# A change to a kernel

A Trainium2 kernel in raw Bass. Each change is traced through the code before it is run; then its result is given, and at the end why.

## The inputs

From the reference program:

~~~python
kernel_name = 'mk_audio_tower_d1_tok_audfeat768_r4_405c2b'
~~~

The reference program's inputs, by name, type and shape:

~~~text
x: float32 [4, 1024, 192]
L0_tok_w_dw: float32 [192, 1, 7]
L0_tok_b_dw: float32 [192]
L0_tok_w_pw: float32 [192, 192, 1]
L0_tok_b_pw: float32 [192]
L0_tok_gamma: float32 [192]
L0_tok_beta: float32 [192]
L0_attn_Wq: float32 [192, 192]
L0_attn_Wk: float32 [192, 192]
L0_attn_Wv: float32 [192, 192]
L0_attn_Wo: float32 [192, 192]
L0_ffn_Wg: float32 [192, 8]
L0_ffn_bg: float32 [8]
L0_ffn_W1: float32 [8, 192, 768]
L0_ffn_b1: float32 [8, 768]
L0_ffn_W2: float32 [8, 768, 192]
L0_ffn_b2: float32 [8, 192]
L0_ffn_Wv: float32 [192]
L0_ffn_bv: float32 []
L0_ffn_Wm: float32 [192]
L0_ffn_bm: float32 []
L0_ffn_Wo: float32 [2, 192]
L0_ffn_bo: float32 [192]
L0_ffn_bk_scale: float32 []
~~~

## The kernel

This version passes the check below. Parts that the changes do not touch are left out, as marked.

~~~python
from contextlib import ExitStack
import concourse.bass as bass
from concourse import mybir
P = 128
F32 = mybir.dt.float32
I32 = mybir.dt.int32
BF16 = mybir.dt.bfloat16
ALU = mybir.AluOpType
ACT = mybir.ActivationFunctionType
AX = mybir.AxisListType.X
B, S, D = 4, 1024, 192
DC = D // 2
TAPS = 7
HALO = TAPS // 2
N = S // 2
NT = N // P
TT = B * NT
NC = D // 2 + 1
NS = D // 2 - 1
HEADS, HD = 12, 16
QUAD = 32
HG = HEADS // 4
PARTS = 3
Q_PART = (0, 0, 0, 1, 1, 1, 2, 2)
K_PART = (0, 1, 2, 0, 1, 2, 0, 1)
STACK_LOADS = len(Q_PART) + 3
PAIRS = HEADS // 2
E, HID = 8, 768
HC = HID // P
SLOT_TILES = TT + E - 1
KEEP = int(N * (1.0 - 0.6))
LCH = 32
CH = N // LCH
GR = 4
SL = LCH // GR
LEVELS = CH.bit_length() - 1
GROUP_SCALE = 2.0 ** -7
ROW = D + 2
EPS_LN = 1e-5
EPS_ATTN = 2e-12
V_MAX, CLAMP = 3.0, 10.0
MAGIC = float(0x5F3759DF)
RSQRT_ROUNDS = 3
class Steps:
    def __init__(self, eng, sem):
        self.eng, self.sem, self.count = eng, sem, 0
    def mark(self, ins):
        ins.then_inc(self.sem, 1)
        self.count += 1
        return ins
    def settle(self, but=0):
        self.eng.wait_ge(self.sem, self.count - but)
    def then(self, ins):
        self.mark(ins)
        self.settle()
def ahead(eng, sem, value):
    if not (isinstance(value, int) and value <= 0):
        eng.wait_ge(sem, value)
def build(nc, t):
    with ExitStack() as ctx:
        def sb(name, shape, dt=F32):
            return ctx.enter_context(nc.sbuf_tensor(name, shape, dt))
        def sem(name):
            return ctx.enter_context(nc.semaphore(name))
        ring = [ctx.enter_context(nc.psum_tensor(f"ring{i}", [P, 2, 512], F32)) for i in range(2)]
        att = [ctx.enter_context(nc.psum_tensor(f"att{i}", [P, 512], F32)) for i in range(HG)]
        misc = ctx.enter_context(nc.psum_tensor("misc", [P, 512], F32))
        ring4 = [r[:, :, :].rearrange("p a (b n) -> p (a b) n", b=2) for r in ring]
# ... lines 69 to 78 left out
        ident = sb("ident", [P, P])
# ... lines 80 to 92 left out
        sin_n = w2[:, NT * N:2 * NT * N].rearrange("p (i n) -> p i n", n=N)
        at = 2 * NT * N
        xin = w2[0:DC, at:at + 2 * (S + 2 * HALO)].rearrange("p (c n) -> p c n", c=2)
        at += 2 * (S + 2 * HALO)
        assert at <= E * HC * D
        w1b_area = sb("w1b", [P, E * HID])
        w1b = w1b_area[0:DC + 1, :]
        stacks = w1b_area[:].bitcast(BF16).rearrange("p (s h n) -> p s h n", s=2, h=HEADS)
        q_stack, k_stack = stacks[:, 0, :, :], stacks[:, 1, :, :]
        idle = sb("idle", [P, 2 * P], BF16)
        wvrow = sb("wvrow", [P, D])
        bvcol = sb("bvcol", [P, 1])
        wof = sb("wof", [DC, D])
        scale3 = sb("scale3", [DC, 1])
        wide = sb("wide", [P, 2 * S])
        conv = wide[0:DC, :].rearrange("p (c n) -> p c n", c=2)
        pooled = sb("pooled", [DC, 2, N])
        gh = sb("gh", [P, NT, D])
        y = sb("y", [P, NT, D])
        taps = y[:].rearrange("p t d -> p (t d)")[0:DC, 0:TAPS * DC].rearrange("p (k c) -> p k c", k=TAPS)
        xn = sb("xn", [P, NT, D])
        xnT = sb("xnT", [DC + 1, 2, N])
        x2T = sb("x2T", [DC + 1, 2, N])
        q_area = sb("q_area", [DC + 1, 2 * HID])
        k_area = sb("k_area", [DC + 1, 2 * HID])
# ... lines 118 to 128 left out
        h_all = sb("h_all", [P, TT, D])
        x2_all = sb("x2_all", [P, TT, ROW])
# ... lines 131 to 152 left out
        token_row = sb("token_row", [P, TT])
        xs = [probs[:, ROW * i:ROW * i + ROW] for i in range(2)]
        at = 2 * ROW
# ... lines 156 to 173 left out
        gp = sb("gp", [P, GR, 4, 4])
        lm = [sb(f"lm{i}", [P, 4, 4]) for i in range(2)]
        size = sb("size", [P, 4])
        start = sb("start", [P, GR, 2, 2])
        sw = sb("sw", [P, 2, GR, 2, 2])
        xp = sb("xp", [P, 2, SL + 1, GR, 4])
        xx = sb("xx", [P, 2, SL + 1, GR])
        fa = sb("fa", [P, 2, SL, GR])
        fb = sb("fb", [P, 6, SL, GR])
        gg = sb("gg", [B * CH, 2, LCH])
        mask_l = sb("mask_l", [B * CH, LCH])
        f3 = wide[0:DC, 0:B * N]
        scan_tab = xn[:].rearrange("p t d -> p (t d)")[:, 0:LEVELS * P + LEVELS * 16 + B * CH + P]
        shift = [scan_tab[:, P * i:P * i + P] for i in range(LEVELS)]
        unit = [scan_tab[:, LEVELS * P + 16 * i:LEVELS * P + 16 * i + 16] for i in range(LEVELS)]
        flip = scan_tab[:, LEVELS * (P + 16):LEVELS * (P + 16) + B * CH]
        both_ways = scan_tab[0:B * CH, LEVELS * (P + 16) + B * CH:]
        def dram(name, shape, dt=F32):
            return nc.dram_tensor(name, shape, dt, kind="Internal").ap()
        part_dram = [dram(f"{n}_parts", (PARTS, HD, HEADS, N), BF16) for n in "qk"]
        xs_dram = dram("tokens_by_expert", (SLOT_TILES * P, ROW))
        ffn_dram = dram("ffn_by_token", (B * N + SLOT_TILES * P, D + 1))
        v_lanes = ffn_dram[0:B * N, D:D + 1].rearrange("(c l) one -> c (l one)", l=LCH)
        sc_dram = dram("scores_linear", (B * N,))
        s_x = sem("x_loaded")
# ... lines 199 to 239 left out
        dve_step, pool_step = sem("dve_step"), sem("pool_step")
# ... lines 241 to 243 left out
        lg_done = sem("logits_done")
# ... lines 245 to 248 left out
        mask_ready, mt_done, mt_copied = sem("mask_ready"), sem("mask_transposed"), sem("mask_t_copied")
        s_mask = sem("mask_in_lanes")
        st_done, st_copied = sem("scores_transposed"), sem("score_t_copied")
        s_sc_out, s_sc_in = sem("scores_stored"), sem("scores_spread")
# ... lines 253 to 256 left out
        s_meta, target_ready = sem("meta_loaded"), sem("targets_ready")
        dn_done, ys_copied = sem("down_done"), sem("expert_out_copied")
        w1_fetched = sem("w1_fetched")
        ys_ready, vc_ready = sem("expert_out_weighted"), sem("v_col_ready")
        s_ys = [sem(f"expert_out_stored{i}") for i in range(2)]
        s_ffn = [sem(f"ffn_loaded{b}") for b in range(B)]
        h_added = sem("ffn_added")
        s_scan, s_lane = sem("scan_tables_loaded"), sem("lanes_loaded")
        lanes_turned = sem("lanes_in_both_directions")
        lm_ready, lm_shifted = sem("lane_products_ready"), sem("lane_products_shifted")
        start_done = sem("lane_starts_done")
        frac_ready, flip_done = sem("fraction_ready"), sem("backward_fraction_flipped")
        feat_ready, s_f3, f3_ones = sem("features_ready"), sem("features_spread"), sem("f3_ones")
        ft_done, out_ready = sem("feature_rows_done"), sem("output_ready")
        block = ctx.enter_context(nc.Block())
        CONV = [(wdw, "w_dw"), (vec2, "vec2"), (ident, "ident")]
        FRONT = [(wpw, "w_pw"), (dft_c, "dft_c"), (cos_n, "cos_n"), (sin_n, "sin_n")]
        ATTN = [(gamma, "gamma"), (beta, "beta"), (wq, "wq"), (wk, "wk"), (wv, "wv"),
                (tri, "tri"), (pick, "pick"), (steps, "steps"), (ones, "ones"), (epscol, "epscol")]
        MOE = [(tri_strict, "tri_strict"), (rev, "rev"), (thr, "thr"), (tidx, "tidx"), (wgm, "wgm"),
               (wvrow, "wvrow"), (bvcol, "bvcol"), (wof, "wof"), (scale3, "scale3"), (token_row, "token_row")]
        TILE_PAIRS = (SLOT_TILES - 1) // 2
        LAST_PAIR = TILE_PAIRS - 1
        assert SLOT_TILES % 2 == 1
        FIRST_SCATTERS = TT // 2 + TT // 4
        WARM_PROJECT, WARM_EXPERTS, WARM_FEATURES = 100, 32, 18
        POOL_BATCHES = B - 1
        def order(front, project, attend):
            front(0)
            project(0)
            front(1)
            attend(0)
            project(1)
            for b in range(1, B):
                if b + 1 < B:
                    front(b + 1)
                attend(b)
                if b + 1 < B:
                    project(b + 1)
        @block.sync
        def _(sp):
            def load(dst, name, s):
                sp.dma_start(dst if isinstance(dst, bass.AP) else dst[:], t[name]).then_inc(s, 16)
            def load_x(b):
                if b > 0:
                    sp.wait_ge(tap_sums_done, 1)
                    sp.wait_ge(conv_done, 2 * b)
                sp.dma_start(xin[:, :, HALO:HALO + S], t["x"][b]).then_inc(s_x, 16)
# ... lines 305 to 313 left out
            for q in range(4):
                sp.dma_start(wo[QUAD * q:QUAD * q + HD, :, :], t["wo"][q]).then_inc(s_wo, 16)
            def front(b):
                if 0 < b < B - 1:
                    load_x(b + 1)
            def project(b):
                def store_parts(dram_, parts, ready, out):
                    for i in range(PARTS):
                        sp.wait_ge(ready[i], b + 1)
                        if b > 0 and i == 0:
                            sp.wait_ge(s_stack, 16 * STACK_LOADS * b)
                        for o in range(2):
                            sp.dma_start(dram_[i, :, 6 * o:6 * o + 6, :].rearrange("d h n -> d (h n)"),
                                         parts[i][:, o, :]).then_inc(out, 16)
# ... lines 328 to 340 left out
            def attend(b):
                pass
# ... lines 343 to 351 left out
            for rows in (slice(0, DC), slice(DC, DC + 1)):
                sp.dma_start(w1b[rows, :], t["w1b"][rows, :]).then_inc(s_w1b, 16)
            sp.wait_ge(wo_done, B)
            sp.dma_start(b2, t["b2"].to_broadcast([P, E * D])).then_inc(s_w2, 16)
            sp.wait_ge(xt_done, B)
            load(scan_tab, "scan_tab", s_scan)
# ... lines 358 to 361 left out
            sp.wait_ge(pw_done, 2 * B)
            sp.dma_start(wide[:], sc_dram[None, :].to_broadcast([P, B * N])).then_inc(s_sc_in, 16)
            sp.wait_ge(s_scatter[0], 16 * FIRST_SCATTERS)
            sp.wait_ge(s_scatter[1], 16 * (TT - FIRST_SCATTERS))
            def load_slots(i, slot):
                sp.dma_start(xs[slot], xs_dram[bass.ds(i * P, P), :]).then_inc(s_xs[slot], 16)
            def load_pair(i):
                for value, slot in ((2 * i, 1), (2 * i + 1, 0)):
                    ahead(sp, xst_done, value)
                    load_slots(value + 1, slot)
            load_slots(0, 0)
            sp.dma_start(meta[:], xs_dram[:, D:ROW].rearrange("(t p) k -> p t k", p=P)).then_inc(s_meta, 16)
            load_pair(0)
            with sp.Fori(1, TILE_PAIRS) as i:
                load_pair(i)
            sp.wait_ge(mt_copied, 1)
            sp.dma_start(mask_l[:], mask_t[:]).then_inc(s_mask, 16)
            sp.wait_ge(s_ys[0], 16 * (TILE_PAIRS + 1))
            sp.wait_ge(s_ys[1], 16 * TILE_PAIRS)
            sp.dma_start(v_raw[0:B * CH, :], v_lanes, allow_slow_non_contiguous=True).then_inc(s_lane, 16)
            sp.wait_ge(t2_done, B)
            for b in range(B):
                sp.dma_start(x2_all[:, NT * b:NT * b + NT, 0:D],
                             ffn_dram[N * b:N * b + N, 0:D].rearrange("(n p) d -> p n d", p=P)
                             ).then_inc(s_ffn[b], 16)
            sp.wait_ge(feat_ready, 1)
            sp.wait_ge(f3_ones, 1)
            for k in range(2):
                sp.dma_start(f3[k:k + 1, :], gg[:, k, :]).then_inc(s_f3, 16)
            for b in range(B):
                sp.wait_ge(out_ready, b + 1)
                sp.dma_start(t["out"][N * b:N * b + N, :].rearrange("(n p) d -> p n d", p=P),
                             h_all[:, NT * b:NT * b + NT, :]).then_inc(s_out, 16)
            sp.wait_ge(s_out, 16 * B)
        @block.gpsimd
        def _(pool):
            nc.gpsimd.memset(idle[:], 0.0).then_inc(idle_zeroed, 1)
            nc.gpsimd.memset(xin[:, :, 0:HALO], 0.0).then_inc(pool_step, 1)
            nc.gpsimd.memset(xin[:, :, HALO + S:], 0.0).then_inc(zeroed, 1)
            nc.gpsimd.memset(wo[:], 0.0).then_inc(zeroed, 1)
            nc.gpsimd.memset(va[:], 0.0).then_inc(pool_step, 1)
            pool.wait_ge(pool_step, 2)
            nc.gpsimd.memset(va[:, :, :, HD:HD + 1], 1.0).then_inc(zeroed, 1)
            def front(b):
                pass
            def project(b):
                pass
            def attend(b):
                if b == 0:
                    pool.wait_ge(s_wa, 16 * len(ATTN))
                for n in range(24 if b < POOL_BATCHES else 0):
                    pool.wait_ge(sq_done, 24 * b + n + 1)
                    diag = prob[:, n % 4, :, 0:P]
                    nc.gpsimd.tensor_tensor(diag, diag, tri[:, None, :].to_broadcast([P, 2, P]),
                                            ALU.mult).then_inc(p_ready, 1)
            order(front, project, attend)
            pool.wait_ge(s_fill, 16)
            pool.wait_ge(x2_ready, B)
            pool.wait_ge(pos_ready, 1)
            for i in range(TT):
                nc.gpsimd.indirect_dma_start(xs_dram, bass.IndirectOffsetOnAxis(pos_i[:, i:i + 1], 0),
                                             x2_all[:, i, :], None).then_inc(s_scatter[i // FIRST_SCATTERS], 16)
            pool.wait_ge(mask_ready, 1)
            nc.gpsimd.memset(f3, 0.0).then_inc(pool_step, 1)
            pool.wait_ge(pool_step, 3)
            nc.gpsimd.memset(f3[0:3, :], 1.0).then_inc(f3_ones, 1)
            def store_slots(i, slot):
                pool.wait_ge(target_ready, i + 1)
                pool.wait_ge(vc_ready, i + 1)
                nc.gpsimd.indirect_dma_start(ffn_dram, bass.IndirectOffsetOnAxis(target[slot][:], 0),
                                             ys[slot], None).then_inc(s_ys[slot], 16)
            for i in range(SLOT_TILES):
                store_slots(i, i % 2)
            for b in range(B):
                pool.wait_ge(s_ffn[b], 16)
                hb = h_all[:, NT * b:NT * b + NT, :]
                nc.gpsimd.tensor_tensor(hb, hb, x2_all[:, NT * b:NT * b + NT, 0:D], ALU.add
                                        ).then_inc(h_added, 1)
        @block.scalar
        def _(act):
            def front(b):
                for half in range(2):
                    act.wait_ge(col_done, 2 * b + half + 1)
                    if b > 0:
                        act.wait_ge(row_done, b)
                    nc.scalar.activation(gh[:, 2 * half:2 * half + 2, :], ring[0][:, half, :].rearrange(
                        "p (i n) -> p i n", i=2)[:, :, 0:D], ACT.Copy).then_inc(gh_copied, 1)
                act.wait_ge(row_done, b + 1)
                if b > 0:
                    act.wait_ge(xn_ready, b)
                nc.scalar.activation(y[:, :, 0:NC], ring4[1][:, :, 0:NC], ACT.Copy).then_inc(a_copied, 1)
            def attend(b):
                for n in range(24):
                    j = n // PAIRS
                    act.wait_ge(s_done, 24 * b + n + 1)
                    if n == 0 and b > 0:
                        act.wait_ge(den_spread, 3 * b)
                    if n >= 4 or b > 0:
                        act.wait_ge(av_done, 24 * b + n - 3)
                    w = N - P * j
                    nc.scalar.activation(prob[:, n % 4, :, 0:w], ring[n % 2][:, :, 0:w], ACT.Square,
                                         bias=ones[:, 0:1], scale=0.25).then_inc(sq_done, 1)
# ... lines 464 to 477 left out
            def project(b):
                act.wait_ge(xt_done, b + 1)
                if b > 0:
                    act.wait_ge(v_done, b)
                nc.scalar.activation(xnT[0:DC, :, :], ring[0][0:DC, :, :], ACT.Copy).then_inc(xt_copied, 1)
                if b > 0:
                    sums(b - 1)
                for s, part, ready1, ready2, rest_ready, r, out in (
# ... lines 486 to 488 left out
                    if b > 0:
                        act.wait_ge(out, 16 * 2 * PARTS * b)
                    nc.scalar.activation(part[0][:], ring[r][0:DC, :, :], ACT.Copy).then_inc(ready1, 1)
                    if r == 0:
                        act.wait_ge(v_done, b + 1)
# ... lines 494 to 515 left out
            for c in range(2):
                nc.scalar.activation(xnT[0:DC, c, :], att[c][0:DC, :], ACT.Copy).then_inc(t2_first_copied, 1)
            for b in range(1, B):
                act.wait_ge(t2_done, b + 1)
                if b >= 2:
                    act.wait_ge(lg_done, b - 1)
                nc.scalar.activation((xnT, x2T)[b % 2][0:DC, :, :], ring[b % 2][0:DC, :, :],
                                     ACT.Copy).then_inc(t2_copied, 1)
# ... lines 524 to 526 left out
            def copy_slots(i, slot):
                act.wait_ge(xst_done, i + 1)
                ahead(act, up_done, i - 1)
                nc.scalar.activation(xsT[slot][0:DC, :, :],
                                     att[slot][0:DC, 0:2 * P].rearrange("p (c n) -> p c n", c=2),
                                     ACT.Copy).then_inc(xst_copied, 1)
            def gelu(i, slot):
                act.wait_ge(up_done, i + 1)
                ahead(act, dn_done, i - 1)
                nc.scalar.activation(hT[slot].rearrange("p (a c) n -> p a (c n)", a=2),
                                     ring[slot][:, :, 0:HID // 2], ACT.Gelu_apprx_tanh).then_inc(gelu_done, 1)
            def pair(i, last=False):
                gelu(2 * i + 1, 1)
                copy_slots(2 * i + 2, 0)
                gelu(2 * i + 2, 0)
                if not last:
                    copy_slots(2 * i + 3, 1)
# ... lines 544 to 551 left out
        def _(dve):
# ... lines 553 to 576 left out
            def layernorm(src, dst):
# ... lines 578 to 593 left out
                st.settle()
            def pool(b):
                for half in range(2):
                    dve.wait_ge(pw_done, 2 * b + half + 1)
                    if b > 0:
                        dve.wait_ge(col_done, 2 * b)
# ... lines 600 to 603 left out
                    for o in range(2):
                        st.settle(but=1 - o)
                        nc.vector.tensor_scalar(pooled[:, o, part], pooled[:, o, part], vec2[:, 1, o:o + 1], 0.0,
                                                ALU.add, ALU.max).then_inc(pool_done, 1)
            def untangle(b):
                dve.wait_ge(a_copied, b + 1)
                sine = ring4[1][:, :, P:P + NS]
                st.then(nc.vector.tensor_tensor(y[:, :, D - 1:NC - 1:-1], y[:, :, 1:NC - 1], sine, ALU.add))
                st.then(nc.vector.tensor_tensor(y[:, :, 1:NC - 1], y[:, :, 1:NC - 1], sine, ALU.subtract))
                nc.vector.tensor_copy(nz[:, 0:1], y[:, 0, 0:1]).then_inc(y_done, 1)
# ... lines 614 to 626 left out
            def front(b):
                pool(b)
                if b == 0:
                    convolve(1, (0,))
                untangle(b)
                normalise(b)
                if b == 0:
                    convolve(1, (1,))
                elif b < B - 1:
                    convolve(b + 1)
# ... lines 637 to 649 left out
            def attend(b):
                if b < POOL_BATCHES:
                    return
                for n in range(24):
                    dve.wait_ge(sq_done, 24 * b + n + 1)
                    diag = prob[:, n % 4, :, 0:P]
                    nc.vector.scalar_tensor_tensor(diag, diag, 1.0, tri[:, None, :].to_broadcast([P, 2, P]),
                                                   ALU.add, ALU.mult).then_inc(p_ready_dve, 1)
            def normalise_again(b):
                layernorm(lambda i: h_all[:, NT * b + i, :], lambda i: x2_all[:, NT * b + i, 0:D])
                nc.vector.tensor_copy(nz[:, 0:1], x2_all[:, NT * b, 0:1]).then_inc(x2_ready, 1)
            def finish(b):
                dve.wait_ge(den_done, b + 1)
# ... lines 663 to 673 left out
                st.then(nc.vector.tensor_tensor(hb, hb, ring4[0][:, :, 0:D], ALU.add))
                nc.vector.tensor_copy(nz[:, 0:1], hb[:, 0, 0:1]).then_inc(attn_added, 1)
                if b != B - 2:
                    normalise_again(b)
# ... lines 678 to 684 left out
            dve.wait_ge(zeroed, 1)
            dve.wait_ge(pool_step, 1)
            convolve(0)
            order(front, project, attend)
            finish(B - 1)
            V = nc.vector
            dve.wait_ge(s_wm, 16 * len(MOE))
            dve.wait_ge(lg_done, B)
            st.then(V.tensor_copy(lg[:], misc[:, 0:16 * TT].rearrange("p (t e) -> p t e", e=16)[:, :, 0:E + 1]))
            le = lg[:, :, 0:E]
            def over(ap):
                return ap[:, :, None].to_broadcast([P, TT, E])
# ... lines 697 to 730 left out
            st.then(V.tensor_reduce(te[:], tiles, AX, ALU.add))
            V.tensor_scalar(te_i[:], te[:], float(E - 1), None, ALU.min).then_inc(te_ready, 1)
            def fetch_w1(i, slot):
                e = dve.value_load(te_i[0:1, bass.ds(i, 1)], min_val=0, max_val=E - 1)
                ahead(dve, up_done, i - 1)
                for k, w in ((0, w1a), (1, w1b)):
                    V.tensor_copy(w1_tile[slot][0:DC + k, k, :], w[0:DC + k, bass.ds(e * HID, HID)]
                                  ).then_inc(w1_fetched, 1)
# ... lines 739 to 744 left out
            dve.wait_ge(st_done, 1)
            V.tensor_copy(score_t[:], misc[0:TT, 256:256 + P]).then_inc(st_copied, 1)
            fetch_w1(0, 0)
            fetch_w1(1, 1)
            st.then(V.memset(qq[:, 0:2, :, :, :], 0.0))
            st.mark(V.memset(qq[:, 1, :, 0, 0:1], 1.0))
            st.mark(V.memset(qq[:, 0, :, 0, 1:2], 1.0))
            st.mark(V.memset(neg_pos[:, 0:1], -GROUP_SCALE))
            st.mark(V.memset(neg_pos[:, 1:2], GROUP_SCALE))
            st.then(V.tensor_scalar(wof[:], wof[:], scale3[:, 0:1], None, ALU.mult))
            dve.wait_ge(s_sc_in, 16)
            for i in range(TT):
                b = i // NT
                if i > 1:
                    st.settle(but=1)
                st.mark(V.tensor_scalar((junk, junk2)[i % 2], wide[:, N * b:N * b + N], score[:, i:i + 1], None,
                                        ALU.is_gt, ALU.add, accum_out=pos[:, i:i + 1]))
            st.settle()
            V.tensor_scalar(mask[:], pos[:], float(KEEP), None, ALU.is_lt).then_inc(mask_ready, 1)
            dve.wait_ge(mt_done, 1)
            V.tensor_copy(mask_t[:], misc[0:TT, 384:384 + P]).then_inc(mt_copied, 1)
            def copy_out(i, slot, pair):
                e = dve.value_load(te_i[0:1, bass.ds(i, 1)], min_val=0, max_val=E - 1)
# ... lines 768 to 779 left out
            def copy_pair(i):
                fetch_w1(2 * i + 2, 0)
                copy_out(2 * i, 0, i)
                fetch_w1(2 * i + 3, 1)
                copy_out(2 * i + 1, 1, i)
# ... lines 785 to 811 left out
            def times(dst, later, earlier):
                st.then(V.tensor_tensor(gp[:], later[:, :, None, :].to_broadcast([P, 4, 4, 4]),
                                        earlier.rearrange("p k j -> p j k")[:, None, :, :]
                                        .to_broadcast([P, 4, 4, 4]), ALU.mult))
                return V.tensor_reduce(dst, gp[:], AX, ALU.add)
            for g in range(1, GR):
# ... lines 818 to 821 left out
            st.then(V.tensor_scalar(size[:, 3:4].bitcast(I32), size[:, 2:3].bitcast(I32), -0.5, MAGIC,
                                    ALU.mult, ALU.add))
            V.tensor_scalar(lm[0][:], whole, size[:, 3:4], None, ALU.mult).then_inc(lm_ready, 1)
            for i in range(LEVELS):
                dve.wait_ge(lm_ready, i + 1)
                dve.wait_ge(lm_shifted, i + 1)
                shifted = misc[:, 16 * i:16 * i + 16].rearrange("p (k j) -> p k j", j=4)
                times(lm[(i + 1) % 2][:], lm[i % 2][:], shifted).then_inc(lm_ready, 1)
            dve.wait_ge(start_done, 1)
            lane_start = misc[:, 64:68]
            st.mark(V.tensor_copy(start[:, 0, :, :].rearrange("p s c -> p (s c)"), lane_start))
            st.then(V.tensor_tensor(gp[:, 0:GR - 1, :, :], gm[:, 0:GR - 1, :, :],
                                    lane_start[:, None, None, :].to_broadcast([P, GR - 1, 4, 4]), ALU.mult))
            st.then(V.tensor_reduce(start[:, 1:GR, :, :].rearrange("p g s c -> p g (s c)"),
                                    gp[:, 0:GR - 1, :, :], AX, ALU.add))
            st.mark(V.tensor_copy(sw[:, 0, :, 0, :], start[:, :, :, 0]))
            st.mark(V.tensor_scalar(sw[:, 0, :, 1, :], start[:, :, :, 1], -1.0, None, ALU.mult))
            st.mark(V.tensor_copy(sw[:, 1, :, 0, :], start[:, :, :, 1]))
            st.then(V.tensor_copy(sw[:, 1, :, 1, :], start[:, :, :, 0]))
            basis = qq[:, 1:SL + 2, :, :, :].rearrange("p l g c s -> p l (g c s)")
            for k in range(2):
                st.mark(V.tensor_tensor(xp[:, k, :, :, :].rearrange("p l g c -> p l (g c)"), basis,
                                        sw[:, k, :, :, :].rearrange("p g c s -> p (g c s)")[:, None, :]
                                        .to_broadcast([P, SL + 1, GR * 4]), ALU.mult))
# ... lines 846 to 848 left out
            new, old = xx[:, :, 1:SL + 1, :], xx[:, :, 0:SL, :]
            st.mark(V.tensor_tensor(fb[:, 0:2, :, :], new[:, ::-1, :, :], old, ALU.mult))
            st.mark(V.tensor_tensor(fb[:, 2:4, :, :], new, old, ALU.mult))
            st.then(V.tensor_tensor(fb[:, 4:6, :, :], old, old, ALU.mult))
            st.mark(V.tensor_tensor(fb[:, 4, :, :], fb[:, 4, :, :], fb[:, 5, :, :], ALU.add))
            st.mark(V.tensor_tensor(fb[:, 0, :, :], fb[:, 0, :, :], fb[:, 1, :, :], ALU.subtract))
            st.then(V.tensor_tensor(fb[:, 2, :, :], fb[:, 2, :, :], fb[:, 3, :, :], ALU.add))
            st.then(V.reciprocal(fb[:, 5, :, :], fb[:, 4, :, :]))
            st.mark(V.tensor_tensor(fa[:, 0, :, :], fb[:, 0, :, :], fb[:, 5, :, :], ALU.mult))
            V.scalar_tensor_tensor(fa[:, 1, :, :], fb[:, 2, :, :], -1.0, fb[:, 5, :, :], ALU.mult, ALU.mult
                                   ).then_inc(frac_ready, 1)
            dve.wait_ge(flip_done, 1)
            dve.wait_ge(s_mask, 16)
            flipped = misc[0:half, P:P + 2 * LCH].rearrange("p (k l g) -> p k l g", k=2, g=GR)
            cc = fb[0:half, 0:2, :, :]
            st.then(V.tensor_tensor(cc, fa[0:half, :, :, :], flipped[:, :, ::-1, ::-1], ALU.add))
            by_step = lambda ap: ap.rearrange("p g l -> p l g")
            st.mark(V.tensor_tensor(cc[:, 0, :, :], cc[:, 0, :, :], by_step(vv[0:half, :, :, 1]), ALU.subtract))
            st.then(V.tensor_scalar(cc[:, 1, :, :], cc[:, 1, :, :], 1.0, None, ALU.add))
            sq = fb[0:half, 2:4, :, :]
            den, rec = fb[0:half, 4, :, :], fb[0:half, 5, :, :]
            st.then(V.tensor_tensor(sq, cc, cc, ALU.mult))
            st.then(V.tensor_tensor(den, sq[:, 0, :, :], sq[:, 1, :, :], ALU.add))
            st.then(V.reciprocal(rec, den))
            gg4 = gg[:].rearrange("p k (g l) -> p k g l", g=GR)
            st.mark(V.tensor_tensor(gg4[:, 0, :, :], cc[:, 0, :, :].rearrange("p l g -> p g l"),
                                    rec.rearrange("p l g -> p g l"), ALU.mult))
            st.then(V.scalar_tensor_tensor(gg4[:, 1, :, :], cc[:, 1, :, :].rearrange("p l g -> p g l"), -1.0,
                                           rec.rearrange("p l g -> p g l"), ALU.mult, ALU.mult))
            st.then(V.tensor_tensor(gg[:], gg[:], mask_l[:, None, :].to_broadcast([half, 2, LCH]), ALU.mult))
            V.tensor_scalar(gg[:], gg[:], CLAMP, -CLAMP, ALU.min, ALU.max).then_inc(feat_ready, 1)
            for b in range(B):
                dve.wait_ge(ft_done, b + 1)
                dve.wait_ge(h_added, b + 1)
                hb = h_all[:, NT * b:NT * b + NT, :]
                V.tensor_tensor(hb, hb, ring4[b % 2][:, :, 0:D], ALU.add).then_inc(out_ready, 1)
        @block.tensor
        def _(pe):
            def keep_clock(n, bank=att[2]):
                for _ in range(n):
                    nc.tensor.matmul(bank[:, 0:2 * P], idle[:, 0:P], idle[:], start=True, stop=True)
            def pointwise(b):
                if b > 0:
# ... lines 892 to 899 left out
                for half in range(2):
                    if b == 0 and half == 1:
                        pe.wait_ge(tap_sums_copied, 1)
                    pe.wait_ge(conv_done, 2 * b + half + 1)
                    for o in range(2):
                        for c in range(2):
# ... lines 906 to 909 left out
            def transform(b):
                for half in range(2):
                    pe.wait_ge(pool_done, 4 * b + 2 * half + 2)
                    for i in (2 * half, 2 * half + 1):
                        for c in range(2):
# ... lines 915 to 966 left out
                def scores(n):
                    j, pr = divmod(n, PAIRS)
                    if n >= 2:
                        pe.wait_ge(sq_done, 24 * b + n - 1)
                    for h in (2 * pr, 2 * pr + 1):
                        last = nc.tensor.matmul(ring[n % 2][:, h % 2, 0:N - P * j],
                                                k_stack[:, h, P * j:P * j + P], q_stack[:, h, P * j:N],
                                                start=True, stop=True)
                    last.then_inc(s_done, 1)
# ... lines 976 to 1001 left out
            def turn(b):
                pe.wait_ge(x2_ready, b + 1)
                if b == 1:
                    pe.wait_ge(attn_added, B)
                if b >= 3:
                    pe.wait_ge(t2_copied, b - 2)
                for c in range(2):
                    dst = att[c][0:DC, :] if b == 0 else ring[b % 2][0:DC, c, :]
                    for i in range(NT):
                        last = nc.tensor.transpose(dst[:, P * i:P * i + P],
                                                   x2_all[:, NT * b + i, DC * c:DC * c + DC], ident[:])
                last.then_inc(t2_done, 1)
            def logits(b):
                for i in range(NT):
                    at = 16 * (NT * b + i)
                    for c in range(2):
                        last = nc.tensor.matmul(misc[:, at:at + E + 1],
                                                (xnT, x2T)[b % 2][0:DC + c, c, P * i:P * i + P],
                                                wgm[0:DC + c, c, :], start=(c == 0), stop=(c == 1))
                last.then_inc(lg_done, 1)
            def finish(b):
                for g in range(HG):
                    if g == 0:
                        pe.wait_ge(pre_copied, min(b + 2, B))
                    else:
                        keep_clock(5, att[g - 1])
# ... lines 1028 to 1102 left out
            nc.tensor.matmul(att[0][:, 0:P], tri_strict[:], ohf, start=True, stop=True)
            nc.tensor.matmul(att[1][:, 0:P], ones[:], ohf, start=True, stop=True).then_inc(cnt_done, 1)
            pe.wait_ge(sc_ready, 1)
            nc.tensor.transpose(misc[0:TT, 256:256 + P], score[:], ident[:]).then_inc(st_done, 1)
            def turn_slots(i, slot, loads):
                pe.wait_ge(s_xs[slot], 16 * loads)
                ahead(pe, xst_copied, i - 1)
                for c in range(2):
                    last = nc.tensor.transpose(att[slot][0:DC, P * c:P * c + P], xs[slot][:, DC * c:DC * c + DC],
                                               ident[:])
                last.then_inc(xst_done, 1)
            def up(i, slot):
                pe.wait_ge(w1_fetched, 2 * i + 2)
                pe.wait_ge(xst_copied, i + 1)
                ahead(pe, gelu_done, i - 1)
                for c in range(HC):
                    for k in range(2):
                        last = nc.tensor.matmul(ring[slot][:, c // 3, P * (c % 3):P * (c % 3) + P],
                                                w1_tile[slot][0:DC + k, k, P * c:P * c + P],
                                                xsT[slot][0:DC + k, k, :], start=(k == 0), stop=(k == 1))
                last.then_inc(up_done, 1)
            def down(i, slot):
                e = pe.value_load(te_i[0:1, bass.ds(i, 1)], min_val=0, max_val=E - 1)
                pe.wait_ge(gelu_done, i + 1)
                ahead(pe, ys_copied, i)
                for c in range(HC):
                    last = nc.tensor.matmul(att[2][:, 0:D], hT[slot][:, c, :],
                                            w2[:, bass.ds((e * HC + c) * D, D)],
                                            start=(c == 0), stop=(c == HC - 1))
                last.then_inc(dn_done, 1)
            pe.wait_ge(te_ready, 1)
            pe.wait_ge(st_copied, 1)
            pe.wait_ge(s_w2, 32)
            def expert_pair(i, last=False):
                up(2 * i + 1, 1)
                turn_slots(2 * i + 2, 0, i + 2)
                down(2 * i, 0)
                up(2 * i + 2, 0)
                if not last:
                    turn_slots(2 * i + 3, 1, i + 2)
                down(2 * i + 1, 1)
# ... lines 1144 to 1147 left out
            turn_slots(1, 1, 1)
            pe.wait_ge(mask_ready, 1)
            nc.tensor.transpose(misc[0:TT, 384:384 + P], mask[:], ident[:]).then_inc(mt_done, 1)
            expert_pair(0)
            with pe.Fori(1, TILE_PAIRS - 1) as i:
                expert_pair(i)
            expert_pair(LAST_PAIR, last=True)
            down(SLOT_TILES - 1, 0)
            pe.wait_ge(ys_copied, SLOT_TILES)
            pe.wait_ge(s_scan, 16)
            pe.wait_ge(s_lane, 16)
            nc.tensor.matmul(misc[:, 256:256 + LCH], both_ways, v_raw[0:B * CH, :], start=True, stop=True
                             ).then_inc(lanes_turned, 1)
            for i in range(LEVELS):
                pe.wait_ge(lm_ready, i + 1)
                at = misc[:, 16 * i:16 * i + 16]
                nc.tensor.matmul(at, shift[i], lm[i % 2][:].rearrange("p i j -> p (i j)"), start=True, stop=False)
                nc.tensor.matmul(at, ident[:], unit[i], start=False, stop=True).then_inc(lm_shifted, 1)
            pe.wait_ge(lm_ready, LEVELS + 1)
            nc.tensor.matmul(misc[:, 64:68], shift[0], lm[LEVELS % 2][:, :, 0], start=True, stop=False)
            nc.tensor.matmul(misc[:, 64:68], ident[:], unit[0][:, 0:16:4], start=False, stop=True
                             ).then_inc(start_done, 1)
            keep_clock(WARM_FEATURES)
            pe.wait_ge(frac_ready, 1)
            nc.tensor.matmul(misc[0:B * CH, P:P + 2 * LCH], flip, fa[:].rearrange("p k l g -> p (k l g)"),
                             start=True, stop=True).then_inc(flip_done, 1)
            keep_clock(WARM_FEATURES)
            pe.wait_ge(feat_ready, 1)
            keep_clock(WARM_FEATURES)
            pe.wait_ge(s_f3, 32)
            for b in range(B):
                if b >= 2:
                    pe.wait_ge(out_ready, b - 1)
                for i in range(NT):
                    last = nc.tensor.matmul(ring4[b % 2][:, i, 0:D],
                                            f3[:, N * b + P * i:N * b + P * i + P], wof[:],
                                            start=True, stop=True)
                last.then_inc(ft_done, 1)
def layouts(inp, np):
    a = {k: np.asarray(v) for k, v in inp.items()}
    def chunked(w):
        return np.ascontiguousarray(w.reshape(2, DC, -1).transpose(1, 0, 2))
    o = {}
    o["x"] = np.ascontiguousarray(a["x"].reshape(B, S, 2, DC).transpose(0, 3, 2, 1))
    o["w_dw"] = chunked(a["L0_tok_w_dw"][:, 0, :])
    o["vec2"] = np.ascontiguousarray(np.stack([a["L0_tok_b_dw"].reshape(2, DC).T, a["L0_tok_b_pw"].reshape(2, DC).T], 1))
    o["w_pw"] = chunked(a["L0_tok_w_pw"][:, :, 0].T)
    o["gamma"] = np.ascontiguousarray(np.broadcast_to(a["L0_tok_gamma"], (P, D)))
    o["beta"] = np.ascontiguousarray(np.broadcast_to(a["L0_tok_beta"], (P, D)))
    def by_dim(w):
        return w.T.reshape(D, 2, PAIRS, HD).transpose(0, 1, 3, 2).reshape(D, D)
# ... lines 1199 to 1232 left out
    wgm[:DC, :, :E] = chunked(a["L0_ffn_Wg"])
    wgm[:DC, :, E] = a["L0_ffn_Wm"].reshape(2, DC).T
    wgm[DC, 1, :E] = a["L0_ffn_bg"]
    wgm[DC, 1, E] = a["L0_ffn_bm"]
    o["wgm"] = wgm
    w1 = a["L0_ffn_W1"].reshape(E, 2, DC, HID).transpose(1, 2, 0, 3).reshape(2, DC, E * HID)
    o["w1a"] = np.ascontiguousarray(w1[0])
    o["w1b"] = np.concatenate([w1[1], a["L0_ffn_b1"].reshape(1, E * HID)], 0)
    o["w2"] = np.ascontiguousarray(a["L0_ffn_W2"].reshape(E, HC, P, D).transpose(2, 0, 1, 3).reshape(P, -1))
    o["b2"] = np.ascontiguousarray(a["L0_ffn_b2"].reshape(1, -1))
    o["wvrow"] = np.ascontiguousarray(np.broadcast_to(a["L0_ffn_Wv"], (P, D)))
    o["bvcol"] = np.ascontiguousarray(np.broadcast_to(a["L0_ffn_bv"], (P, 1)))
    o["wof"] = np.concatenate([a["L0_ffn_Wo"], a["L0_ffn_bo"][None, :], np.zeros((DC - 3, D), f)], 0)
    o["scale3"] = np.ascontiguousarray(np.broadcast_to(a["L0_ffn_bk_scale"], (DC, 1)))
    return o
def kernel(**inputs):
    import numpy as np
    import concourse.bacc as bacc
    from concourse.bass_utils import run_bass_kernel_spmd as run
    nc = bacc.Bacc("TRN2", target_bir_lowering=False, num_devices=1)
    arrays, t = {}, {}
    for name, a in layouts(inputs, np).items():
        arrays[f"in_{name}"] = a
        t[name] = nc.dram_tensor(f"in_{name}", a.shape, mybir.dt.from_np(a.dtype), kind="ExternalInput").ap()
    t["out"] = nc.dram_tensor("out_0", (B * N, D), F32, kind="ExternalOutput").ap()
    build(nc, t)
    r = run(nc, [arrays], core_ids=[0])
    return r.results[0]["out_0"].reshape(B, N, D)
~~~

## The check

Each version is built for the chip and then run in the instruction-level simulator with its race detector on. The run must end, and the outputs must be finite and agree with the reference within bounds. A version can fail by a data race, a semaphore race, a deadlock, NaN or inf, wrong values, a read of memory that it has not written, or a refusal by the build. The simulator fills memory that was never written with NaN and refuses most reads of bytes that still belong to an earlier tile.

## Change 1, to the kernel above

~~~diff
--- before.py
+++ after.py
@@ -102,8 +102,8 @@
         idle = sb("idle", [P, 2 * P], BF16)
         wvrow = sb("wvrow", [P, D])
         bvcol = sb("bvcol", [P, 1])
-        wof = sb("wof", [DC, D])
-        scale3 = sb("scale3", [DC, 1])
+        scale3 = sb("scale3", [P, 1])
+        onecol = sb("onecol", [P, 1])
         wide = sb("wide", [P, 2 * S])
         conv = wide[0:DC, :].rearrange("p (c n) -> p c n", c=2)
         pooled = sb("pooled", [DC, 2, N])
@@ -182,7 +182,14 @@
         fb = sb("fb", [P, 6, SL, GR])
         gg = sb("gg", [B * CH, 2, LCH])
         mask_l = sb("mask_l", [B * CH, LCH])
-        f3 = wide[0:DC, 0:B * N]
+        wof = wide[:, 0:NT * D]
+        lane_rows = x2T[0:B * CH, 0, 0:2 * P].rearrange("p (k m) -> p k m", k=2)
+        lane_q = x2T[0:B * CH, 0, 2 * P:2 * P + 4]
+        mask_q = x2T[0:B * CH, 1, 0:P].rearrange("p (q l) -> p q l", q=4)
+        by_q = x2T[0:B * CH, 1, P:3 * P].rearrange("p (k q l) -> p k q l", k=2, q=4)
+        f_rows = xp[:].rearrange("p k l g c -> p (k l g c)")[:, 0:P]
+        sums_of = [ring[0][:, 0, :], ring[0][:, 1, :], ring[1][:, 0, :], ring[1][:, 1, :],
+                   att[0], att[1], att[2], misc]
         scan_tab = xn[:].rearrange("p t d -> p (t d)")[:, 0:LEVELS * P + LEVELS * 16 + B * CH + P]
         shift = [scan_tab[:, P * i:P * i + P] for i in range(LEVELS)]
         unit = [scan_tab[:, LEVELS * P + 16 * i:LEVELS * P + 16 * i + 16] for i in range(LEVELS)]
@@ -260,26 +267,26 @@
         ys_ready, vc_ready = sem("expert_out_weighted"), sem("v_col_ready")
         s_ys = [sem(f"expert_out_stored{i}") for i in range(2)]
         s_ffn = [sem(f"ffn_loaded{b}") for b in range(B)]
-        h_added = sem("ffn_added")
         s_scan, s_lane = sem("scan_tables_loaded"), sem("lanes_loaded")
         lanes_turned = sem("lanes_in_both_directions")
         lm_ready, lm_shifted = sem("lane_products_ready"), sem("lane_products_shifted")
         start_done = sem("lane_starts_done")
         frac_ready, flip_done = sem("fraction_ready"), sem("backward_fraction_flipped")
-        feat_ready, s_f3, f3_ones = sem("features_ready"), sem("features_spread"), sem("f3_ones")
-        ft_done, out_ready = sem("feature_rows_done"), sem("output_ready")
+        s_wof, s_rows = sem("feature_weights_loaded"), sem("row_tables_loaded")
+        feat_ready, rows_done, rows_copied = sem("features_ready"), sem("features_in_rows"), sem("feature_rows_copied")
+        ft_done, out_ready = sem("feature_terms_done"), sem("output_ready")
         block = ctx.enter_context(nc.Block())
         CONV = [(wdw, "w_dw"), (vec2, "vec2"), (ident, "ident")]
         FRONT = [(wpw, "w_pw"), (dft_c, "dft_c"), (cos_n, "cos_n"), (sin_n, "sin_n")]
         ATTN = [(gamma, "gamma"), (beta, "beta"), (wq, "wq"), (wk, "wk"), (wv, "wv"),
                 (tri, "tri"), (pick, "pick"), (steps, "steps"), (ones, "ones"), (epscol, "epscol")]
         MOE = [(tri_strict, "tri_strict"), (rev, "rev"), (thr, "thr"), (tidx, "tidx"), (wgm, "wgm"),
-               (wvrow, "wvrow"), (bvcol, "bvcol"), (wof, "wof"), (scale3, "scale3"), (token_row, "token_row")]
+               (wvrow, "wvrow"), (bvcol, "bvcol"), (onecol, "onecol"), (scale3, "scale3"), (token_row, "token_row")]
         TILE_PAIRS = (SLOT_TILES - 1) // 2
         LAST_PAIR = TILE_PAIRS - 1
         assert SLOT_TILES % 2 == 1
         FIRST_SCATTERS = TT // 2 + TT // 4
-        WARM_PROJECT, WARM_EXPERTS, WARM_FEATURES = 100, 32, 18
+        WARM_PROJECT, WARM_EXPERTS, WARM_FEATURES, WARM_ROWS = 100, 32, 14, 10
         POOL_BATCHES = B - 1
         def order(front, project, attend):
             front(0)
@@ -376,6 +383,9 @@
                 load_pair(i)
             sp.wait_ge(mt_copied, 1)
             sp.dma_start(mask_l[:], mask_t[:]).then_inc(s_mask, 16)
+            sp.dma_start(wof, t["wof"]).then_inc(s_wof, 16)
+            sp.wait_ge(lg_done, B)
+            sp.dma_start(x2T[0:B * CH, 0, 0:2 * P + 4], t["row_tab"]).then_inc(s_rows, 16)
             sp.wait_ge(s_ys[0], 16 * (TILE_PAIRS + 1))
             sp.wait_ge(s_ys[1], 16 * TILE_PAIRS)
             sp.dma_start(v_raw[0:B * CH, :], v_lanes, allow_slow_non_contiguous=True).then_inc(s_lane, 16)
@@ -384,12 +394,8 @@
                 sp.dma_start(x2_all[:, NT * b:NT * b + NT, 0:D],
                              ffn_dram[N * b:N * b + N, 0:D].rearrange("(n p) d -> p n d", p=P)
                              ).then_inc(s_ffn[b], 16)
-            sp.wait_ge(feat_ready, 1)
-            sp.wait_ge(f3_ones, 1)
-            for k in range(2):
-                sp.dma_start(f3[k:k + 1, :], gg[:, k, :]).then_inc(s_f3, 16)
             for b in range(B):
-                sp.wait_ge(out_ready, b + 1)
+                sp.wait_ge(out_ready, 2 * b + 2)
                 sp.dma_start(t["out"][N * b:N * b + N, :].rearrange("(n p) d -> p n d", p=P),
                              h_all[:, NT * b:NT * b + NT, :]).then_inc(s_out, 16)
             sp.wait_ge(s_out, 16 * B)
@@ -421,10 +427,6 @@
             for i in range(TT):
                 nc.gpsimd.indirect_dma_start(xs_dram, bass.IndirectOffsetOnAxis(pos_i[:, i:i + 1], 0),
                                              x2_all[:, i, :], None).then_inc(s_scatter[i // FIRST_SCATTERS], 16)
-            pool.wait_ge(mask_ready, 1)
-            nc.gpsimd.memset(f3, 0.0).then_inc(pool_step, 1)
-            pool.wait_ge(pool_step, 3)
-            nc.gpsimd.memset(f3[0:3, :], 1.0).then_inc(f3_ones, 1)
             def store_slots(i, slot):
                 pool.wait_ge(target_ready, i + 1)
                 pool.wait_ge(vc_ready, i + 1)
@@ -432,11 +434,6 @@
                                              ys[slot], None).then_inc(s_ys[slot], 16)
             for i in range(SLOT_TILES):
                 store_slots(i, i % 2)
-            for b in range(B):
-                pool.wait_ge(s_ffn[b], 16)
-                hb = h_all[:, NT * b:NT * b + NT, :]
-                nc.gpsimd.tensor_tensor(hb, hb, x2_all[:, NT * b:NT * b + NT, 0:D], ALU.add
-                                        ).then_inc(h_added, 1)
         @block.scalar
         def _(act):
             def front(b):
@@ -751,7 +748,7 @@
             st.mark(V.memset(qq[:, 0, :, 0, 1:2], 1.0))
             st.mark(V.memset(neg_pos[:, 0:1], -GROUP_SCALE))
             st.mark(V.memset(neg_pos[:, 1:2], GROUP_SCALE))
-            st.then(V.tensor_scalar(wof[:], wof[:], scale3[:, 0:1], None, ALU.mult))
+            st.settle()
             dve.wait_ge(s_sc_in, 16)
             for i in range(TT):
                 b = i // NT
@@ -825,10 +822,19 @@
             for i in range(LEVELS):
                 dve.wait_ge(lm_ready, i + 1)
                 dve.wait_ge(lm_shifted, i + 1)
-                shifted = misc[:, 16 * i:16 * i + 16].rearrange("p (k j) -> p k j", j=4)
+                shifted = (att[0], misc)[i % 2][:, 16 * i:16 * i + 16].rearrange("p (k j) -> p k j", j=4)
                 times(lm[(i + 1) % 2][:], lm[i % 2][:], shifted).then_inc(lm_ready, 1)
+                dve.wait_ge(s_ffn[i], 16)
+                hb = h_all[:, NT * i:NT * i + NT, :]
+                st.mark(V.tensor_tensor(hb, hb, x2_all[:, NT * i:NT * i + NT, 0:D], ALU.add))
+            dve.wait_ge(s_wof, 16)
+            dve.wait_ge(s_rows, 16)
+            dve.wait_ge(s_mask, 16)
+            st.mark(V.tensor_scalar(wof, wof, scale3[:, 0:1], None, ALU.mult))
+            st.mark(V.tensor_tensor(mask_q, mask_l[:, None, :].to_broadcast([B * CH, 4, LCH]),
+                                    lane_q[:, :, None].to_broadcast([B * CH, 4, LCH]), ALU.mult))
             dve.wait_ge(start_done, 1)
-            lane_start = misc[:, 64:68]
+            lane_start = att[0][:, 64:68]
             st.mark(V.tensor_copy(start[:, 0, :, :].rearrange("p s c -> p (s c)"), lane_start))
             st.then(V.tensor_tensor(gp[:, 0:GR - 1, :, :], gm[:, 0:GR - 1, :, :],
                                     lane_start[:, None, None, :].to_broadcast([P, GR - 1, 4, 4]), ALU.mult))
@@ -858,7 +864,6 @@
             V.scalar_tensor_tensor(fa[:, 1, :, :], fb[:, 2, :, :], -1.0, fb[:, 5, :, :], ALU.mult, ALU.mult
                                    ).then_inc(frac_ready, 1)
             dve.wait_ge(flip_done, 1)
-            dve.wait_ge(s_mask, 16)
             flipped = misc[0:half, P:P + 2 * LCH].rearrange("p (k l g) -> p k l g", k=2, g=GR)
             cc = fb[0:half, 0:2, :, :]
             st.then(V.tensor_tensor(cc, fa[0:half, :, :, :], flipped[:, :, ::-1, ::-1], ALU.add))
@@ -875,13 +880,18 @@
                                     rec.rearrange("p l g -> p g l"), ALU.mult))
             st.then(V.scalar_tensor_tensor(gg4[:, 1, :, :], cc[:, 1, :, :].rearrange("p l g -> p g l"), -1.0,
                                            rec.rearrange("p l g -> p g l"), ALU.mult, ALU.mult))
-            st.then(V.tensor_tensor(gg[:], gg[:], mask_l[:, None, :].to_broadcast([half, 2, LCH]), ALU.mult))
-            V.tensor_scalar(gg[:], gg[:], CLAMP, -CLAMP, ALU.min, ALU.max).then_inc(feat_ready, 1)
+            st.then(V.tensor_scalar(gg[:], gg[:], CLAMP, -CLAMP, ALU.min, ALU.max))
+            V.tensor_tensor(by_q, gg[:, :, None, :].to_broadcast([half, 2, 4, LCH]),
+                            mask_q[:, None, :, :].to_broadcast([half, 2, 4, LCH]), ALU.mult
+                            ).then_inc(feat_ready, 1)
+            dve.wait_ge(rows_done, 1)
+            V.tensor_scalar(f_rows, misc[:, 0:P], onecol[:, 0:1], None, ALU.add).then_inc(rows_copied, 1)
             for b in range(B):
                 dve.wait_ge(ft_done, b + 1)
-                dve.wait_ge(h_added, b + 1)
-                hb = h_all[:, NT * b:NT * b + NT, :]
-                V.tensor_tensor(hb, hb, ring4[b % 2][:, :, 0:D], ALU.add).then_inc(out_ready, 1)
+                for i in range(2):
+                    hb = h_all[:, NT * b + 2 * i:NT * b + 2 * i + 2, :]
+                    V.tensor_tensor(hb, hb, sums_of[2 * b + i][:, 0:2 * D].rearrange("p (t d) -> p t d", d=D),
+                                    ALU.add).then_inc(out_ready, 1)
         @block.tensor
         def _(pe):
             def keep_clock(n, bank=att[2]):
@@ -1159,30 +1169,34 @@
             nc.tensor.matmul(misc[:, 256:256 + LCH], both_ways, v_raw[0:B * CH, :], start=True, stop=True
                              ).then_inc(lanes_turned, 1)
             for i in range(LEVELS):
+                at = (att[0], misc)[i % 2][:, 16 * i:16 * i + 16]
+                nc.tensor.matmul(at, ident[:], unit[i], start=True, stop=False)
                 pe.wait_ge(lm_ready, i + 1)
-                at = misc[:, 16 * i:16 * i + 16]
-                nc.tensor.matmul(at, shift[i], lm[i % 2][:].rearrange("p i j -> p (i j)"), start=True, stop=False)
-                nc.tensor.matmul(at, ident[:], unit[i], start=False, stop=True).then_inc(lm_shifted, 1)
+                nc.tensor.matmul(at, shift[i], lm[i % 2][:].rearrange("p i j -> p (i j)"), start=False, stop=True
+                                 ).then_inc(lm_shifted, 1)
+            nc.tensor.matmul(att[0][:, 64:68], ident[:], unit[0][:, 0:16:4], start=True, stop=False)
             pe.wait_ge(lm_ready, LEVELS + 1)
-            nc.tensor.matmul(misc[:, 64:68], shift[0], lm[LEVELS % 2][:, :, 0], start=True, stop=False)
-            nc.tensor.matmul(misc[:, 64:68], ident[:], unit[0][:, 0:16:4], start=False, stop=True
+            nc.tensor.matmul(att[0][:, 64:68], shift[0], lm[LEVELS % 2][:, :, 0], start=False, stop=True
                              ).then_inc(start_done, 1)
             keep_clock(WARM_FEATURES)
             pe.wait_ge(frac_ready, 1)
             nc.tensor.matmul(misc[0:B * CH, P:P + 2 * LCH], flip, fa[:].rearrange("p k l g -> p (k l g)"),
                              start=True, stop=True).then_inc(flip_done, 1)
-            keep_clock(WARM_FEATURES)
+            keep_clock(WARM_ROWS)
             pe.wait_ge(feat_ready, 1)
-            keep_clock(WARM_FEATURES)
-            pe.wait_ge(s_f3, 32)
-            for b in range(B):
-                if b >= 2:
-                    pe.wait_ge(out_ready, b - 1)
-                for i in range(NT):
-                    last = nc.tensor.matmul(ring4[b % 2][:, i, 0:D],
-                                            f3[:, N * b + P * i:N * b + P * i + P], wof[:],
-                                            start=True, stop=True)
-                last.then_inc(ft_done, 1)
+            for k in range(2):
+                last = nc.tensor.matmul(misc[:, 0:P], lane_rows[:, k, :],
+                                        by_q[:, k, :, :].rearrange("p q l -> p (q l)"),
+                                        start=(k == 0), stop=(k == 1))
+            last.then_inc(rows_done, 1)
+            pe.wait_ge(rows_copied, 1)
+            for i in range(2):
+                for b in range(B):
+                    rows = slice(QUAD * b, QUAD * b + QUAD)
+                    last = nc.tensor.matmul(sums_of[2 * b + i][:, 0:2 * D], f_rows[rows, :],
+                                            wof[rows, 2 * D * i:2 * D * i + 2 * D], start=True, stop=True)
+                    if i == 1:
+                        last.then_inc(ft_done, 1)
 def layouts(inp, np):
     a = {k: np.asarray(v) for k, v in inp.items()}
     def chunked(w):
@@ -1242,8 +1256,16 @@
     o["b2"] = np.ascontiguousarray(a["L0_ffn_b2"].reshape(1, -1))
     o["wvrow"] = np.ascontiguousarray(np.broadcast_to(a["L0_ffn_Wv"], (P, D)))
     o["bvcol"] = np.ascontiguousarray(np.broadcast_to(a["L0_ffn_bv"], (P, 1)))
-    o["wof"] = np.concatenate([a["L0_ffn_Wo"], a["L0_ffn_bo"][None, :], np.zeros((DC - 3, D), f)], 0)
-    o["scale3"] = np.ascontiguousarray(np.broadcast_to(a["L0_ffn_bk_scale"], (DC, 1)))
+    wof = np.zeros((B, QUAD, NT, D), f)
+    for i in range(NT):
+        wof[:, 2 * i:2 * i + 2, i, :] = a["L0_ffn_Wo"]
+    wof[:, 2 * NT, :, :] = a["L0_ffn_bo"]
+    o["wof"] = wof.reshape(P, NT * D)
+    o["onecol"] = (p % QUAD == 2 * NT).astype(f)[:, None]
+    row = QUAD * (m // CH) + 2 * (m % CH // 4)
+    o["row_tab"] = np.concatenate([p[None, :] == row[:, None] + k for k in range(2)]
+                                  + [m[:, None] % 4 == np.arange(4)[None, :]], 1).astype(f)
+    o["scale3"] = np.ascontiguousarray(np.broadcast_to(a["L0_ffn_bk_scale"], (P, 1)))
     return o
 def kernel(**inputs):
     import numpy as np
~~~

### Trace

1. Hunks in order.
   - SBUF: `wof` and `scale3` tensors go; `scale3` becomes [P,1] and `onecol` [P,1] is new.
   - Views: `f3` becomes `wof = wide[:, 0:768]`. `lane_rows`, `lane_q`, `mask_q`, `by_q` lie in `x2T`; `f_rows` lies in `xp`. `sums_of` lists eight PSUM banks.
   - Semaphores: `h_added`, `s_f3`, `f3_ones` go; `s_wof`, `s_rows`, `rows_done`, `rows_copied` come.
   - MOE list: `onecol` replaces `wof`; WARM counts change.
   - SP: loads of `wof` and `row_tab`; the f3 spreading goes; `out_ready` is waited at 2b+2.
   - Pool: f3 memsets and h adds go.
   - DVE: wof scaling moves; lane products alternate `att[0]`/`misc`; h adds move in; `mask_q`, `by_q`, `f_rows`; two output adds per batch.
   - PE: ident matmul first; one rows matmul pair; eight K=32 matmuls.
   - layouts: new tables.

2. Space and counts. `wof` [DC,D] F32 gave 768 B per partition; `onecol` adds 4 B, so SBUF shrinks. MOE keeps ten entries, so `16 * len(MOE)` is still 160. The name `s_wof` is created once and met only by one DMA's 16.

3. Does the `wof` load overwrite `wide` while the rank comparison still reads it? The comparisons read `wide[:, N*b:N*b+N]`, then `st.settle()`, then the mask op raises `mask_ready`. PE transposes on that (`mt_done`), DVE copies and raises `mt_copied`. SP issues the load after `sp.wait_ge(mt_copied, 1)`, in order. The old code memset `f3` on these columns after `mask_ready`, partitions 0-95. Closed by the `mt_copied` chain.

4. Does the `row_tab` load hit live `x2T`? Its bytes are partitions 0-63, chunk 0, columns 0-259. The printed readers are `logits(b)` for odd b, the last b=3; SP waits `lg_done` at 4. ACT's writes to x2T are covered because the batch-3 logits need its copy. Whether `xsT` or another view aliases x2T stands in left-out lines. No printed line shows an alias, and this remains the main unseen spot.

5. Lane products. CH=16, so LEVELS=4, equal to B, and `s_ffn[i]` is in range.
   - i=0: PE writes ident into `att[0][0:16]` with start before `lm_ready` 1. The last earlier readers of att[0] are ACT's `copy_slots`; PE's `up(22,0)` waited for `xst_copied` 23. Clear.
   - i=1: ident goes to misc 16:32 while DVE may read att[0]. Separate banks. DVE's earlier misc reads precede `lm_ready` 1, which PE already waited for at i=0; the exact read lies among left-out lines, and the old first matmul on misc had that same edge.
   - i=2: ident to att[0] 32:48. Is DVE still reading att[0] from i=0? PE's i=1 shift matmul waited for `lm_ready` 2, raised by the reduce after the `st.then` multiply that read PSUM. Finished.
   - i=3: misc again, after `lm_ready` 3, so the read of i=1 is over.
   - Tail: att[0] 64:68 after `lm_ready` 4, so the i=2 read is over; the shift waits for 5.
   
   A start clears bits across a bank, per the Trainium skill's PSUM page. Is another group open in that bank then? The att[0] group of i=0 got its second matmul before i=2 began, and misc likewise. The sum is ident*unit plus shift*lm, the same two terms exchanged.

6. h adds. DVE waits `s_ffn[i]` and adds `x2_all` to `h_all`, marked. SP reaches these loads after `s_ys`, `s_lane` and `t2_done`, none fed by this DVE loop, so no cycle appears. The next `times` settles each add; the last is settled by `st.then` in the start computation. Pool no longer touches h_all. The final adds therefore read settled values.

7. Removed waits. Pool lost `mask_ready` and `pool_step` 3, which guarded only f3. The `pool_step` count now ends at 2 and `zeroed` is unchanged. `st.settle()` replaces the `st.then` that held the memsets' settle.

8. DVE's new operands. `scale3` and `onecol` arrive under `s_wm`. The `wof` scaling and `mask_q` follow waits on `s_wof`, `s_rows`, `s_mask`; both are marked and settled by later `st.then`. `by_q` takes [64,2,4,32], three free dims, as `gp` does. All SBUF inputs start at partition 0, so the quadrant condition for two-input VectorE instructions holds.

9. Is `f_rows` over `xp` free? xp has 288 elements per partition and 128 are used. Its consumers fill `xx` before `new, old` are read; those steps were settled by the following thens. `f_rows` is written after `rows_done`. Clear.

10. Rows matmul: K=64, `lane_rows[:, k, :]` gives 128 output rows, `by_q` 128 columns. Output row is 32b + 2(ch//4) + k, column (ch%4)*32 + l. For lane 21: b=1, ch=5, row 34+k, column 32+l; token 160+l is tile 1, position 32+l. Right. It starts misc 0:128 after `feat_ready`, when `flipped` has been read and settled. The clamp now precedes the 0/1 mask; 0 lies inside the clamp, so the product is equal.

11. Weights: `wof[b, 2i:2i+2, i, :] = Wo`, row 8 is bo for all tiles, others zero. `onecol` sets row 8 in each quadrant to 1, since the matmul leaves zero there. Row 34+k meets tile 1 of batch 1 only. The bias is scaled as before. Whether `p` and `m` are `arange(P)` and `arange(64)` is in left-out lines of layouts; the uses fit only those shapes.

12. Eight matmuls with K=32 at partitions 0,32,64,96. The PSUM page raises a collision for unordered writes from different row tiles of one tiling mode into one quadrant of a bank. Do any share one? Indices 2b+i run 0..7: ring[0] two banks, ring[1] two, att[0..2], misc, all distinct. Width 384 F32 fits 512. misc (index 7) is rewritten after `rows_copied`, so DVE's read is finished. att[2] is last written by `keep_clock` before `feat_ready`, a full-row matmul on the same engine; the rows matmuls' completion, seen through `rows_copied`, lies after it, as the TensorE page says matmuls finish in program order. ring was read by GELU, and PE waited for `gelu_done` in `down`.

13. Completion. `ft_done` is raised for i=1, b=0..3; the i=0 matmuls were issued earlier and complete in order. b=0: bank 0 and 1 ready at 1; DVE reads those while PE writes banks 3, 5, 7. No bank overlap. `out_ready` rises to 2, 4, 6, 8, matching `2 * b + 2`. Bank 2b+i covers tiles 2i and 2i+1, matching `h_all[:, NT*b+2*i : +2]`. One PSUM operand per add.

14. Weighing. No printed line yields a race, hang, illegal operand or shifted value. The riskiest access is the `row_tab` write into x2T, closed for its printed readers by `sp.wait_ge(lg_done, B)`; a hidden alias could make it a data race. The bank alternation is closed by `lm_ready` i. The forecast is a pass.

Verdict before the run: it passes the check (chance of passing: 76 in 100).

### Result

The version passed the check. It also gave the right result on a Trainium2 chip.

## Why change 1 passed

A near version failed with a data race:

~~~text
PsumBankConflict: PSUM bank conflict (core 0): DVE READ(misc) and the earlier PE WRITE(misc) both use PSUM bank 7, partitions 0-31, and nothing orders them: the earlier instruction is PE instruction #1825 and engine DVE is only synchronized with PE instructions through #1824.
Prior Instruction I-4949 :  PE Matmult out=[dt.float32@misc_set:[[512, 128], [1, 16]]] in=[dt.float32@xn_set+512:[[768, 128], [1, 16]], dt.float32@ident_set:[[128, 128], [1, 128]]] start_tensor_calc=True stop_tensor_calc=False tile_size=(128, 128) tile_position=(0, 0) 
[cut]
~~~

From that version to this one:

~~~diff
--- before.py
+++ after.py
@@ -823,5 +823,5 @@
                 dve.wait_ge(lm_ready, i + 1)
                 dve.wait_ge(lm_shifted, i + 1)
-                shifted = misc[:, 16 * i:16 * i + 16].rearrange("p (k j) -> p k j", j=4)
+                shifted = (att[0], misc)[i % 2][:, 16 * i:16 * i + 16].rearrange("p (k j) -> p k j", j=4)
                 times(lm[(i + 1) % 2][:], lm[i % 2][:], shifted).then_inc(lm_ready, 1)
                 dve.wait_ge(s_ffn[i], 16)
@@ -835,5 +835,5 @@
                                     lane_q[:, :, None].to_broadcast([B * CH, 4, LCH]), ALU.mult))
             dve.wait_ge(start_done, 1)
-            lane_start = misc[:, 64:68]
+            lane_start = att[0][:, 64:68]
             st.mark(V.tensor_copy(start[:, 0, :, :].rearrange("p s c -> p (s c)"), lane_start))
             st.then(V.tensor_tensor(gp[:, 0:GR - 1, :, :], gm[:, 0:GR - 1, :, :],
@@ -1170,12 +1170,12 @@
                              ).then_inc(lanes_turned, 1)
             for i in range(LEVELS):
-                at = misc[:, 16 * i:16 * i + 16]
+                at = (att[0], misc)[i % 2][:, 16 * i:16 * i + 16]
                 nc.tensor.matmul(at, ident[:], unit[i], start=True, stop=False)
                 pe.wait_ge(lm_ready, i + 1)
                 nc.tensor.matmul(at, shift[i], lm[i % 2][:].rearrange("p i j -> p (i j)"), start=False, stop=True
                                  ).then_inc(lm_shifted, 1)
-            nc.tensor.matmul(misc[:, 64:68], ident[:], unit[0][:, 0:16:4], start=True, stop=False)
+            nc.tensor.matmul(att[0][:, 64:68], ident[:], unit[0][:, 0:16:4], start=True, stop=False)
             pe.wait_ge(lm_ready, LEVELS + 1)
-            nc.tensor.matmul(misc[:, 64:68], shift[0], lm[LEVELS % 2][:, :, 0], start=False, stop=True
+            nc.tensor.matmul(att[0][:, 64:68], shift[0], lm[LEVELS % 2][:, :, 0], start=False, stop=True
                              ).then_inc(start_done, 1)
             keep_clock(WARM_FEATURES)
~~~

The riskiest edit moves `nc.tensor.matmul(at, ident[:], unit[i], start=True, stop=False)` ahead of `pe.wait_ge(lm_ready, i + 1)`. Before the change both matmuls stood behind that wait.

In the near version `at` was always in `misc`. Its message names PE #1825: output `misc` columns 0 to 15, input `xn_set+512`. Since `unit[0]` starts at `LEVELS * P` = 512, this is trip 0's hoisted matmul. DVE is synchronised only through #1824, likely the `lanes_turned` matmul. The DVE read is not identified; it is likely the left-out read of that result, in the same bank.

The deciding rule is in the message and the Trainium skill's PSUM page: two engines must be ordered per bank and quadrant, even at different columns.

`(att[0], misc)[i % 2]` puts trip 0 in `att[0]`, whose last `copy_slots` reader finished before `up(22, 0)` passed `xst_copied` 23. Trip 1's write to `misc` follows `lm_ready` 1; trip 2 returns to `att[0]` after `lm_ready` 2, trip 3 to `misc` after 3, and the 64:68 write to `att[0]` after 4. From trip 2 on, each reuse thus waits for the reduce that follows the DVE read of that bank; `lm_ready` 1 is raised by the `V.tensor_scalar` that writes `lm[0]`. In the near version the later trips would likely conflict too; no run shows this.

The trace in hindsight. The forecast was right. Step 5 decided it: it walked all four trips and the tail and found the wait that frees each bank.

One false phrase, in step 6: "after `s_ys`, `s_lane` and `t2_done`". SP waits for `s_ys[0]`, `s_ys[1]` and `t2_done`; it issues the DMA that raises `s_lane` and does not wait for it. The finding of no cycle stands.

Step 14 ranked the `row_tab` write into `x2T` as riskiest; the near run points to the hoisted matmul's bank. Step 5's DVE reads of `misc` before the loop, step 4's aliases, step 9's `xx` fill and step 11's `p` and `m` rest on left-out lines. The pass settles these for the simulator, and the chip result was also right.

To carry over. When a PSUM matmul is hoisted above a semaphore wait, check whether that wait also kept it off a bank another engine still reads, at any column, and trace bank alternation from trip 0 through the matmul after the loop.
